# A change to a kernel

A Trainium2 kernel in raw Bass. Each change is traced through the code before it is run; then its result is given, and at the end why.

## The inputs

From the reference program:

~~~python
kernel_name = 'mk_adj_preln_d4_adj_r2_848ea0'
~~~

The reference program's inputs, by name, type and shape:

~~~text
x: float32 [64, 128, 384]
adj: float32 [64, 128, 128]
L0_gnn_Wq: float32 [384, 384]
L0_gnn_bq: float32 [384]
L0_gnn_Wk: float32 [384, 384]
L0_gnn_bk: float32 [384]
L0_gnn_Wv: float32 [384, 384]
L0_gnn_bv: float32 [384]
L0_gnn_beta: float32 []
L1_gnn_W_left: float32 [384, 384]
L1_gnn_b_left: float32 [384]
L1_gnn_W_self: float32 [384, 384]
L1_gnn_b_self: float32 [384]
L1_gnn_W_right: float32 [384, 384]
L1_gnn_b_right: float32 [384]
L1_gnn_gamma: float32 [384]
L1_gnn_beta: float32 [384]
L2_gnn_Wl: float32 [2, 384, 384]
L2_gnn_bl: float32 [2, 384]
L2_gnn_Ws: float32 [2, 384, 384]
L2_gnn_bs: float32 [2, 384]
L2_gnn_Wr: float32 [2, 384, 384]
L2_gnn_br: float32 [2, 384]
L2_gnn_ln_w: float32 [2, 384]
L2_gnn_ln_b: float32 [2, 384]
L3_gnn_Wq: float32 [384, 384]
L3_gnn_Wk: float32 [384, 384]
L3_gnn_Wv: float32 [384, 384]
L3_gnn_bv: float32 [384]
L3_gnn_Wo: float32 [384, 384]
L3_gnn_bo: float32 [384]
~~~

## The kernel

This version passes the check below. Parts that the changes do not touch are left out, as marked.

~~~python
from contextlib import ExitStack
import numpy as np
import concourse.bass as bass
from concourse import mybir
F32 = mybir.dt.float32
F16 = mybir.dt.float16
I32 = mybir.dt.int32
ALU = mybir.AluOpType
ACT = mybir.ActivationFunctionType
AX = mybir.AxisListType
G = 64
P = 128
D = 384
C = D // P
H = 12
HD = D // H
# ... lines 17 to 27 left out
class Turn:
    def __init__(self, eng, phase, t, values=None):
        self.eng, self.phase, self.t, self.values = eng, phase, t, values
# ... lines 31 to 39 left out
    def done(self, k=0, each=1, base=None):
        base = self.phase.base if base is None else base
# ... lines 42 to 54 left out
    def __init__(self, base=0, first=2, last=2, after=0):
        self.base, self.first, self.last, self.after = base, first, last, after
# ... lines 57 to 69 left out
class TwoLayerPhase(Phase):
# ... lines 71 to 79 left out
    def run(self, eng, step):
        for t in range(self.first):
            step(Turn(eng, self, t))
        with eng.Fori(self.first // 2 + 1, G - 1) as i:
            values = {"i": i}
            step(Turn(eng, self, (2, -1), values))
            step(Turn(eng, self, (2, 0), values))
        for t in range(self.tasks - self.last, self.tasks + self.after):
            step(Turn(eng, self, t))
def wait(eng, sem, value):
    if isinstance(value, int) and value <= 0:
        return
    eng.wait_ge(sem, value)
# ... lines 93 to 96 left out
def build(nc, ins, out):
    with ExitStack() as ctx:
        def sb(stack, name, shape, dt=F32):
            return stack.enter_context(nc.sbuf_tensor(name, shape, dt))
        semaphores = {}
        def sem(name):
            if name not in semaphores:
                semaphores[name] = ctx.enter_context(nc.semaphore(name))
            return semaphores[name]
        banks = [ctx.enter_context(nc.psum_tensor(f"bank{b}", [P, 512], F32)) for b in range(8)]
        x = sb(ctx, "x", [P, G, D])
        raw = sb(ctx, "raw_weights", [P, 6, C, D])
        raw_bias = sb(ctx, "raw_bias", [P, 10, D])
# ... lines 110 to 118 left out
        scale = sb(ctx, "weight_scale", [P, 4])
        unscale = sb(ctx, "weight_unscale", [P, 4])
        tables_ready = sem("tables_ready")
        weights_loaded = sem("weights_loaded")
# ... lines 123 to 135 stand in the diff
                self.work = [(k, c) for k in sorted(self.group_of) for c in range(C)]
                self.to_reduce = [(g, n, raw[:, k]) for g, (ms, _) in enumerate(groups) for n, k in enumerate(ms)]
                self.to_reduce += [(g, len(ms), raw_bias[:, bs[0]:bs[-1] + 1]) for g, (ms, bs) in enumerate(groups) if bs]
                self.to_load = [(raw[:, k], src.rearrange("(c p) n -> p c n", p=P)) for k, src in enumerate(matrices)]
                self.to_load += [(raw_bias[:, k] if src.shape[-1] > 1 else raw_bias[:, k, 0:1], src.partition_broadcast(P))
                                 for k, src in enumerate(biases)]
                self.begun = False
            def load(self, sp, number=None):
                for dst, src in self.to_load[:number]:
                    sp.dma_start(dst, src).then_inc(weights_loaded, 16)
                    weights_asked[0] += 16
                del self.to_load[:number]
                self.all_loaded = weights_asked[0]
            def link(self, dve, ins_):
                self.count["chain"] += 1
                ins_.then_inc(w_chain, 1)
                dve.wait_ge(w_chain, self.count["chain"])
            def largest(self, dve, number=None):
# ... lines 154 to 156 left out
                    dve.wait_ge(weights_loaded, self.all_loaded)
                last = None
                for g, n, src in self.to_reduce[:number]:
                    last = dve.tensor_reduce(amax[:, g, n:n + 1], src, AX.XY, ALU.max, apply_absolute_value=True)
# ... lines 161 to 178 stand in the diff
                dve.wait_ge(w_all_max, self.n_prepared + 1)
                self.link(dve, dve.tensor_scalar(pow2[:, :].bitcast(I32), gall[:, :].bitcast(I32), EXPONENT, None,
                                                 ALU.bitwise_and))
                self.link(dve, dve.tensor_scalar(pow2[:, :], pow2[:, :], 2.0 ** -60, None, ALU.max))
                self.link(dve, dve.reciprocal(scale[:, :], pow2[:, :]))
                dve.tensor_scalar(scale[:, :], scale[:, :], TOP, None, ALU.mult)
                dve.tensor_scalar(unscale[:, :], pow2[:, :], 1.0 / TOP, None, ALU.mult).then_inc(w_scaled, 1)
                dve.wait_ge(w_scaled, self.n_prepared + 1)
            def find_largest_of_all(self, pool):
                pool.wait_ge(w_reduced, self.n_prepared + 1)
                pool.partition_all_reduce(gall[:, :], gmax[:, :], P, bass.bass_isa.ReduceOp.max).then_inc(w_all_max, 1)
            def _source(self, n, k, c):
                return banks[n % 6][:, 0:D] if self.transposed else raw[:, k, c]
            def split_low(self, dve):
                for n, (k, c) in enumerate(self.work):
                    dve.wait_ge(w_hi_ready, self.n_split + n + 1)
                    g = self.group_of[k]
                    dve.scalar_tensor_tensor(out=self.w_lo[:, k, c], in0=self._source(n, k, c), scalar=scale[:, g:g + 1],
                                             in1=self.w_hi[:, k, c], op0=ALU.mult, op1=ALU.subtract).then_inc(w_lo_ready, 1)
            def split_high(self, act):
                act.wait_ge(w_scaled, self.n_prepared + 1)
                for n, (k, c) in enumerate(self.work):
# ... lines 201 to 203 left out
                    act.activation(self.w_hi[:, k, c], self._source(n, k, c), ACT.Copy,
                                   scale=scale[:, g:g + 1]).then_inc(w_hi_ready, 1)
            def turn(self, pe):
                pe.wait_ge(weights_loaded, self.all_loaded)
                for n, (k, c) in enumerate(self.work):
                    if n >= 6:
                        pe.wait_ge(w_lo_ready, self.n_split + n - 5)
                    for e in range(C):
                        mm = pe.transpose(banks[n % 6][:, c128(e)], raw[:, k, e, c128(c)], ident[:, :])
                    mm.then_inc(w_turned, 1)
            def bias_rows_high(self, act, rows, parts):
                act.wait_ge(w_scaled, self.n_prepared + 1)
                for n, biases, g in parts:
                    act.activation(rows[:, n:n + len(biases)], raw_bias[:, biases[0]:biases[-1] + 1], ACT.Copy,
                                   scale=scale[:, g:g + 1]).then_inc(w_bias, 1)
                    self.count["bias"] += 1
            def bias_rows_low(self, dve, rows, parts):
                dve.wait_ge(w_bias, self.bias_before + len(parts))
                for n, biases, g in parts:
                    low = rows[32:33, n:n + len(biases)]
                    dve.scalar_tensor_tensor(out=low, in0=raw_bias[32:33, biases[0]:biases[-1] + 1],
                                             scalar=scale[32:33, g:g + 1], in1=low, op0=ALU.mult,
                                             op1=ALU.subtract).then_inc(w_kept, 1)
        def make_tables(pool):
            made = sem("tables_made")
# ... lines 229 to 237 left out
            pool.affine_select(out=ident[:, :], in_=ident[:, :], compare_op=ALU.not_equal, fill=1.0,
                               base=0, pattern=[[-1, P]], channel_multiplier=1)
            pool.affine_select(out=beside[:, 0, :], in_=beside[:, 0, :], compare_op=ALU.is_gt, fill=0.0,
                               base=0, pattern=[[-1, P]], channel_multiplier=1)
            pool.affine_select(out=beside[:, 1, :], in_=beside[:, 1, :], compare_op=ALU.is_gt, fill=0.0,
                               base=0, pattern=[[1, P]], channel_multiplier=-1).then_inc(tables_ready, 1)
        def attention(tag, weights, last_layer, next_weights, extras, bias_rows=None, v_bias=None, minus_beta=None, out_bias=None):
            w_hi, w_lo = weights.w_hi, weights.w_lo
            with ExitStack() as s:
# ... lines 247 to 251 left out
                bias = sb(s, f"{tag}_minus_score_bias", [P, 2, P])
# ... lines 253 to 305 left out
                phase = Phase(G, first=4, after=2) if last_layer else Phase(0, last=4, after=2)
                def hTs(n_, k, c):
                    return hT[0][:, n_.slot(k), c128(c)], hT[1][:, n_.slot(k), c128(c)]
                with nc.Block() as block:
                    @block.sync
                    def _(sp):
# ... lines 312 to 319 left out
                        def write(n_, k):
                            before, ready = n_.done(k - 1, 16, base=0), n_.done(k, base=0)
                            wait_apart(sp, (out_written, before), (result_ready, ready))
                            sp.dma_start(out[n_.graph(k)], result[:, n_.slot(k), :]).then_inc(out_written, 16)
                        def step(n_):
# ... lines 325 to 335 left out
                            if next_weights and isinstance(n_.t, int) and n_.t < 2:
                                weights.ready(sp)
# ... lines 338 to 340 left out
                        phase.run(sp, step)
# ... lines 342 to 344 left out
                    def _(pool):
# ... lines 346 to 350 left out
                        def norm(n_, k):
# ... lines 352 to 355 left out
                            pool.tensor_tensor(ln[:, 1:2], ve[:, 1:2], ln[:, 0:1], ALU.mult).then_inc(ln_ready, 1)
                        def add_to_x(n_, k):
                            wait(pool, attended_ready, n_.done(k))
                            wait(pool, x_done, n_.done(k - 1))
                            pool.tensor_tensor(xsum[:, :], attended[:, :], v_bias[:, :], ALU.add).then_inc(xsum_ready, 1)
# ... lines 361 to 363 left out
                        def add_out_bias(n_, k):
                            wait_apart(pool, (result_ready, n_.done(k - 1, base=0)))
                            pool.tensor_tensor(xsum[:, :], x[:, n_.graph(k), :], out_bias[:, :], ALU.add).then_inc(xsum_ready, 1)
                        def fold_scores(n_):
                            wait(pool, max_ready[C - 1], n_.done())
                            wait(pool, quarter_ready, n_.done(-1, base=0))
                            pool.tensor_tensor(half[:, :, :], scores[:, :, 0:P // 2], scores[:, :, P // 2:P],
                                               ALU.add).then_inc(half_ready, 1)
                            wait(pool, half_ready, n_.done(base=0))
                            wait(pool, ssum_ready, n_.done(-1, base=0))
                            pool.tensor_tensor(quarter[:, :, :], half[:, :, 0:P // 4], half[:, :, P // 4:P // 2],
                                               ALU.add).then_inc(quarter_ready, 1)
                        def step(n_):
                            if isinstance(n_.t, int) and n_.t == 0:
# ... lines 378 to 383 stand in the diff
                            if n_.has(2):
                                norm(n_, 2)
                            if last_layer and n_.has(0):
                                fold_scores(n_)
                        phase.run(pool, step)
                    @block.scalar
                    def _(act):
                        act.preload_act_table(ACT.Exp)
                        act.wait_ge(tables_ready, 1)
                        def normed(n_, k):
                            wait_apart(act, (ln_ready, n_.done(k)), (hT_psum, n_.done(k - 1)))
                            act.activation(h[:, :], x[:, n_.graph(k), :], ACT.Relu, bias=ln[:, 1:2],
                                           scale=ln[:, 0:1]).then_inc(h_ready, 1)
# ... lines 397 to 400 left out
                        def exponents(n_, k, c):
                            wait(act, max_ready[c], n_.done(k))
                            wait(act, pT_psum[c], n_.done(k - 2))
                            for i in range(HC * c, HC * c + HC):
                                last = act.activation(probs[:, n_.slot(k), i, :], scores[:, i, :], ACT.Exp,
                                                      bias=nmax[:, n_.slot(k), i:i + 1], scale=-1.0)
                            last.then_inc(probs_ready[c], 1)
                        def q_split(n_, k):
                            wait(act, q_psum, n_.done(k))
                            act.activation(qT[0][:, :], q_bank[:, 0:D], ACT.Copy, scale=q_unscale[:, 0:1]).then_inc(q_hi, 1)
                        def k_split(n_, k):
                            wait(act, k_psum, n_.done(k))
                            act.activation(kT[0][:, :], k_bank[:, 0:D], ACT.Copy, scale=unscale[:, 1:2]).then_inc(k_hi, 1)
# ... lines 414 to 422 left out
                        def o_split(n_, k):
                            wait(act, oT_psum, n_.done(k, base=0))
# ... lines 425 to 459 left out
                    def _(dve):
# ... lines 461 to 473 left out
                        def drop_masked(n_, k):
                            wait(dve, adj_loaded, n_.done(k, 16))
                            if not last_layer:
                                wait(dve, bias_ready, n_.done(k - 1))
                                dve.tensor_scalar(drop[:, :], adj_tile[:, n_.slot(k), :], 0.0, -MASKED, ALU.is_le,
                                                  ALU.mult).then_inc(drop_ready, 1)
                        def score_bias(n_, k):
                            a = adj_tile[:, n_.slot(k), :]
                            if last_layer:
                                dve.tensor_scalar(bias[:, n_.slot(k), :], a, -1.0, None, ALU.mult).then_inc(bias_ready, 1)
                            else:
                                wait(dve, drop_ready, n_.done(k))
                                dve.scalar_tensor_tensor(out=bias[:, n_.slot(k), :], in0=a, scalar=minus_beta[:, 0:1],
                                                         in1=drop[:, :], op0=ALU.mult, op1=ALU.add).then_inc(bias_ready, 1)
                        def turned_lo(n_, k):
                            wait(dve, hT_hi, n_.done(k))
                            dve.tensor_tensor(hT[1][:, n_.slot(k), :], hT_bank[:, 0:D], hT[0][:, n_.slot(k), :],
                                              ALU.subtract).then_inc(hT_lo, 1)
# ... lines 492 to 503 left out
                        def score_sums(n_, k):
                            wait(dve, quarter_ready, n_.done(k, base=0))
                            dve.tensor_reduce(ssum[:, :], quarter[:, :, :], AX.X, ALU.add).then_inc(ssum_ready, 1)
                        def nonzero_sums(n_, k):
                            wait(dve, ssum_ready, n_.done(k, base=0))
                            dve.tensor_scalar(nonzero[:, :], ssum[:, :], 0.0, None, ALU.not_equal).then_inc(nonzero_ready, 1)
                        def kept_rows(n_, k):
                            wait(dve, nonzero_ready, n_.done(k, base=0))
                            dve.scalar_tensor_tensor(out=keep[:, n_.slot(k), :], in0=nmax[:, n_.slot(k), :], scalar=0.0,
                                                     in1=nonzero[:, :], op0=ALU.not_equal, op1=ALU.max).then_inc(keep_ready, 1)
                        def q_split(n_, k):
                            wait(dve, q_hi, n_.done(k))
                            dve.scalar_tensor_tensor(out=qT[1][:, :], in0=q_bank[:, 0:D], scalar=q_unscale[:, 0:1],
                                                     in1=qT[0][:, :], op0=ALU.mult, op1=ALU.subtract).then_inc(q_lo, 1)
                        def k_split(n_, k):
                            wait(dve, k_hi, n_.done(k))
                            dve.scalar_tensor_tensor(out=kT[1][:, :], in0=k_bank[:, 0:D], scalar=unscale[:, 1:2],
                                                     in1=kT[0][:, :], op0=ALU.mult, op1=ALU.subtract).then_inc(k_lo, 1)
                        def v_split(n_, k):
                            wait(dve, v_hi, n_.done(k))
                            dve.tensor_tensor(v[1][:, n_.slot(k), :, 0:HD], v_bank[:, 0:D].rearrange("p (h e) -> p h e", h=H),
                                              v[0][:, n_.slot(k), :, 0:HD], ALU.subtract).then_inc(v_lo, 1)
                        def p_split(n_, k, c):
                            wait(dve, pT_hi[c], n_.done(k))
                            hs = slice(HC * c, HC * c + HC)
                            dve.tensor_tensor(pT[1][:, hs, :], pT_banks[c][:, :].rearrange("p (h q) -> p h q", h=HC),
                                              pT[0][:, hs, :], ALU.subtract).then_inc(pT_lo[c], 1)
# ... lines 531 to 533 left out
                        def row_scales(n_, k):
                            wait(dve, rsum_ready, n_.done(k))
                            if last_layer:
                                wait(dve, keep_ready, n_.done(k, base=0))
                                dve.scalar_tensor_tensor(out=rnorm[:, :], in0=rsum[:, :], scalar=unscale[:, 2:3],
                                                         in1=keep[:, n_.slot(k), :], op0=ALU.mult, op1=ALU.mult).then_inc(rnorm_ready, 1)
                            else:
                                dve.tensor_scalar(rnorm[:, :], rsum[:, :], unscale[:, 2:3], None, ALU.mult).then_inc(rnorm_ready, 1)
                        def attend(n_, k):
                            wait(dve, rnorm_ready, n_.done(k))
                            wait(dve, oT_psum if last_layer else xsum_ready, n_.done(k - 1, base=0))
                            dve.tensor_tensor(attended[:, :].rearrange("p (h e) -> p h e", h=H), pv[:, :, 0:HD],
                                              rnorm[:, :].unsqueeze(2).to_broadcast([P, H, HD]), ALU.mult).then_inc(attended_ready, 1)
                        def o_split(n_, k):
                            wait(dve, oT_hi, n_.done(k, base=0))
                            dve.tensor_tensor(oT[1][:, :], oT_bank[:, 0:D], oT[0][:, :], ALU.subtract).then_inc(oT_lo, 1)
                        def add_result(n_, k):
                            wait(dve, o_psum, n_.done(k, base=0))
                            wait(dve, xsum_ready, n_.done(k))
                            wait(dve, out_written, n_.done(k - 2, 16, base=0))
                            dve.scalar_tensor_tensor(out=result[:, n_.slot(k), :], in0=o_bank[:, 0:D], scalar=unscale[:, 3:4],
                                                     in1=xsum[:, :], op0=ALU.mult, op1=ALU.add).then_inc(result_ready, 1)
                        def step(n_):
                            if isinstance(n_.t, int) and n_.t == 0:
                                for k in (0, 1):
                                    stats(n_, k)
                                    mean_var(n_, k)
                                    var_eps(n_, k)
                                turned_lo(n_, 0)
                                weights.find_scales(dve)
# ... lines 564 to 572 stand in the diff
                                k_split(n_, 0)
                            if n_.has(-2):
                                row_sums(n_, -2)
                            if n_.has(1):
# ... lines 577 to 606 left out
                            if last_layer and n_.has(-1):
                                kept_rows(n_, -1)
                            if last_layer and n_.has(-2):
                                add_result(n_, -2)
                            if n_.has(-1):
                                for c in range(C):
# ... lines 613 to 621 left out
                    def _(pe):
                        pe.wait_ge(tables_ready, 1)
                        def turn_h(n_, k):
                            wait(pe, hT_lo, n_.done(k - 1))
                            if last_layer:
                                wait(pe, result_ready, n_.done(k - 4, base=0))
# ... lines 628 to 631 left out
                        def project_turned(n_, k, w, bank, ready):
# ... lines 633 to 640 left out
                            mm.then_inc(ready, 1)
                        def project_v(n_, k):
                            wait(pe, v_lo, n_.done(k - 1))
                            if last_layer:
                                wait(pe, oT_lo, n_.done(k - 2, base=0))
                            for c in range(C):
                                mm = three_products(pe, v_bank[:, 0:D], hTs(n_, k, c), (w_hi[:, 2, c], w_lo[:, 2, c]),
                                                    first=c == 0, last=c == C - 1)
                            mm.then_inc(v_psum, 1)
                        def score(n_):
                            wait_apart(pe, (q_lo, n_.done()), (k_lo, n_.done()))
                            for m in range(C):
                                for a, b in ((0, 0), (0, 1), (1, 0)):
                                    for j in range(HC):
                                        rows = slice(HD * j, HD * j + HD)
                                        mm = pe.matmul(s_banks[j][:, c128(m)], qT[a][rows, c128(m)], kT[b][rows, c128(m)],
# ... lines 657 to 663 left out
                        def attend(n_, k):
                            wait(pe, v_lo, n_.done(k))
                            for c in range(C):
# ... lines 667 to 673 left out
                        def turn_o(n_, k):
                            wait(pe, attended_ready, n_.done(k))
                            wait(pe, v_lo, n_.done(k + 1 if n_.has(k + 1) else k))
                            for c in range(C):
                                mm = pe.transpose(oT_bank[:, c128(c)], attended[:, c128(c)], ident[:, :])
                            mm.then_inc(oT_psum, 1)
                        def project_out(n_, k):
                            wait(pe, oT_lo, n_.done(k, base=0))
                            if n_.has(k + 3):
                                wait(pe, hT_lo, n_.done(k + 3))
                            for c in range(C):
                                mm = three_products(pe, o_bank[:, 0:D], (oT[0][:, c128(c)], oT[1][:, c128(c)]),
                                                    (w_hi[:, 3, c], w_lo[:, 3, c]), first=c == 0, last=c == C - 1)
                            mm.then_inc(o_psum, 1)
                        def step(n_):
# ... lines 689 to 698 stand in the diff
                                project_turned(n_, 0, 1, k_bank, k_psum)
                            if n_.has(0):
                                score(n_)
# ... lines 702 to 709 left out
                            if n_.has(0):
                                wait(pe, max_ready[C - 1], n_.done())
                            if n_.has(-1):
                                for c in range(C):
# ... lines 714 to 723 left out
                        phase.run(pe, step)
# ... lines 725 to 732 left out
        def directed(tag, phase, graph_base, weights, extras, bias_rows, tables, next_weights):
            w_hi, w_lo = weights.w_hi, weights.w_lo
            with ExitStack() as s:
# ... lines 736 to 775 left out
                with nc.Block() as block:
                    @block.sync
                    def _(sp):
                        def step(n_):
# ... lines 780 to 783 left out
                            if isinstance(n_.t, int) and 1 <= n_.t < phase.first:
                                weights.ready(sp)
                                next_weights.load(sp, None if n_.t == phase.first - 1 else 2)
                        phase.run(sp, step)
                    @block.gpsimd
                    def _(pool):
                        pool.wait_ge(tables_ready, 1)
                        def norm(n_, k):
# ... lines 792 to 795 left out
                            pool.tensor_tensor(ln[:, 1:2], ve[:, 1:2], ln[:, 0:1], ALU.mult).then_inc(d["ln_ready"], 1)
                        def ctx_norm(n_, k):
# ... lines 798 to 801 left out
                            pool.tensor_tensor(cln[:, 1:2], cve[:, 1:2], cln[:, 0:1], ALU.mult).then_inc(d["cln_ready"], 1)
                        def sides_lo(n_):
                            wait(pool, d["a_hi"], n_.done())
                            pool.tensor_tensor(sidesv[1][:, :, :], sides[:, :, :], sidesv[0][:, :, :],
                                               ALU.subtract).then_inc(d["a_lo"], 1)
                        def right_lo(n_):
                            wait(pool, d["r_hi"], n_.done())
                            pool.tensor_tensor(rightv[1][:, :], right[:, :], rightv[0][:, :], ALU.subtract).then_inc(d["r_lo"], 1)
                        def gain(n_, k):
                            wait(pool, d["o_ready"], n_.done(k))
                            wait(pool, d["tail_ready"], n_.done(k - 1))
                            pool.tensor_tensor(og[:, :], o[:, :], tables[n_.kind(k)][0], ALU.mult).then_inc(d["gained"], 1)
# ... lines 814 to 819 left out
                                    wait(pool, d["x_done"], n_.graph_done(k - 1, graph_base))
                            pool.tensor_tensor(ob[:, :], og[:, :], tables[n_.kind(k)][1], ALU.add).then_inc(d["tail_ready"], 1)
                        def step(n_):
                            if isinstance(n_.t, int) and n_.t == 0:
# ... lines 824 to 829 stand in the diff
                            if n_.has(0):
                                sides_lo(n_)
                                right_lo(n_)
                            if n_.has(-1):
# ... lines 834 to 837 left out
                        phase.run(pool, step)
                    @block.scalar
                    def _(act):
                        act.preload_act_table(ACT.Exp)
                        act.wait_ge(tables_ready, 1)
                        def normed(n_, k):
                            wait_apart(act, (d["ln_ready"], n_.graph_done(k, graph_base)), (d["hT_psum"], n_.done(k - 1)))
                            act.activation(h[:, :], x[:, n_.graph(k), :], ACT.Relu, bias=ln[:, 1:2],
                                           scale=ln[:, 0:1]).then_inc(d["h_ready"], 1)
# ... lines 847 to 849 left out
                        def exponent(n_):
                            wait(act, d["nmax_ready"], n_.done())
                            wait(act, d["den_ready"], n_.done(-1))
                            act.activation(e[:, :], u_bank[:, 0:P], ACT.Exp, bias=nmax[:, 0:1], scale=scalev,
# ... lines 854 to 861 left out
                        def weighted_own(n_):
# ... lines 863 to 865 left out
                            act.activation(own[:, :], s_bank[:, 0:D], ACT.Copy, scale=diag[:, 0:1]).then_inc(d["own_ready"], 1)
                        def norm_ctx(n_, k):
                            wait(act, d["cln_ready"], n_.done(k))
                            wait(act, d["gained"], n_.done(k - 1))
                            act.activation(o[:, :], cx[:, :], ACT.Identity, bias=cln[:, 1:2],
                                           scale=cln[:, 0:1]).then_inc(d["o_ready"], 1)
# ... lines 872 to 902 left out
                    def _(dve):
# ... lines 904 to 909 left out
                        def var_eps(n_, k):
# ... lines 911 to 913 left out
                            dve.tensor_scalar(ve[:, 1:2], mv[:, 0:1], -1.0, None, ALU.mult).then_inc(d["var_ready"], 1)
                        def turned_lo(n_, k):
                            wait(dve, d["hT_hi"], n_.done(k))
                            dve.tensor_tensor(hT[1][:, n_.slot(k), :], hT_bank[:, 0:D], hT[0][:, n_.slot(k), :],
                                              ALU.subtract).then_inc(d["hT_lo"], 1)
                        def row_max(n_):
# ... lines 920 to 922 left out
                            dve.tensor_scalar(nmax[:, :], nraw[:, :], scalev, None, ALU.mult).then_inc(d["nmax_ready"], 1)
# ... lines 924 to 932 left out
                        def denominator(n_):
                            dve.scalar_tensor_tensor(out=den[:, :], in0=zsum[:, :], scalar=1e-10, in1=tsum[:, :],
                                                     op0=ALU.mult, op1=ALU.add).then_inc(d["den_ready"], 1)
                        def scaled_denominator(n_):
                            wait(dve, d["den_ready"], n_.done())
                            g = group[n_.kind()]
                            dve.tensor_scalar(scaled_den[:, :], den[:, :], scale[:, g:g + 1], None,
                                              ALU.mult).then_inc(d["scaled_den_ready"], 1)
                        def scaled_eps(n_):
                            wait(dve, d["scaled_den_ready"], n_.done())
                            dve.scalar_tensor_tensor(out=eps[:, :], in0=scaled_den[:, :], scalar=EPS_LN, in1=scaled_den[:, :],
                                                     op0=ALU.mult, op1=ALU.mult).then_inc(d["eps_ready"], 1)
                        def part_sides(n_):
                            wait(dve, d["a_lo"], n_.done(-1))
                            wait(dve, d["eT_psum"], n_.done())
                            dve.tensor_tensor(sides[:, :, :], e_bank[:, 0:P].unsqueeze(1).to_broadcast([P, 2, P]),
                                              beside[:, :, :], ALU.mult).then_inc(d["a_sum"], 1)
                        def left_lo(n_):
                            wait(dve, d["l_hi"], n_.done())
                            dve.tensor_tensor(leftv[1][:, :], left[:, :], leftv[0][:, :], ALU.subtract).then_inc(d["l_lo"], 1)
                        def biased(n_, psum_sem, sum_sem, lo_sem, full, bank, bias):
                            wait(dve, psum_sem, n_.done())
                            wait(dve, lo_sem, n_.done(-1))
                            dve.tensor_tensor(full[:, :], bank[:, 0:D], bias, ALU.add).then_inc(sum_sem, 1)
# ... lines 957 to 967 left out
                        def context_var_eps(n_, k):
# ... lines 969 to 972 left out
                            dve.tensor_scalar(cve[:, 1:2], cmv[:, 0:1], -1.0, None, ALU.mult).then_inc(d["cvar_ready"], 1)
# ... lines 974 to 978 left out
                        def step(n_):
                            stats_ahead = n_.has(2) and n_.kind(2) != "second"
                            if isinstance(n_.t, int) and n_.t == 0:
                                for k in (0, 1):
                                    stats(n_, k)
                                    mean_var(n_, k)
# ... lines 985 to 992 stand in the diff
                                row_max(n_)
                            if n_.has(-1):
                                context_stats(n_, -1)
# ... lines 996 to 1020 left out
                            if isinstance(n_.t, int) and n_.t >= phase.tasks - phase.last:
                                next_weights.largest(dve, 1 if n_.has(0) else 2)
                        phase.run(dve, step)
                    @block.tensor
                    def _(pe):
# ... lines 1026 to 1042 left out
                        def project(n_, part, bank, ready):
# ... lines 1044 to 1053 left out
                            mm.then_inc(ready, 1)
                        def step(n_):
                            if isinstance(n_.t, int) and n_.t == 0:
                                turn_h(n_, 0)
                                weights.turn(pe)
                                weights.ready(pe)
# ... lines 1060 to 1078 left out
                        phase.run(pe, step)
        def names(prefix, *rest):
            return [ins[f"{prefix}_gnn_{r}"] for r in rest]
        W0 = Weights(names("L0", "Wq", "Wk", "Wv"), names("L0", "bq", "bk", "bv", "beta"),
# ... lines 1083 to 1088 left out
        W3 = Weights(names("L3", "Wq", "Wk", "Wv", "Wo"), names("L3", "bv", "bo"), [([k], []) for k in range(4)], True)
        with ExitStack() as s:
            w_hi, w_lo = (sb(s, f"L0_w_{a}", [P, 3, C, D], F16) for a in ("hi", "lo"))
            bias_rows = sb(s, "L0_bias_rows", [P, 2, D], F16)
# ... lines 1093 to 1105 stand in the diff
        for tag, phase, base, weights, next_weights, kinds in (
                ("L1", Phase(0, first=4, last=6, after=2), 0, W1, W2, ("only",)),
                ("L2", TwoLayerPhase(G, first=3, last=3, after=2), G, W2, W3, ("first", "second"))):
            with ExitStack() as s:
                w_hi, w_lo = (sb(s, f"{tag}_w_{a}", [P, 3 * len(kinds), C, D], F16) for a in ("hi", "lo"))
                bias_rows = sb(s, f"{tag}_bias_rows", [P, len(kinds), D], F16)
                kept_rows = sb(s, f"{tag}_gain_offset_biases", [P, len(kinds), 4, D])
# ... lines 1113 to 1139 stand in the diff
                    mm = three_products(pe, banks[6][:, 0:D], (bvT16[0][:, c, :], bvT16[1][:, c, :]),
# ... lines 1141 to 1155 stand in the diff
        "L2_gnn_ln_w", "L2_gnn_ln_b", "L3_gnn_Wq", "L3_gnn_Wk", "L3_gnn_Wv", "L3_gnn_bv", "L3_gnn_Wo", "L3_gnn_bo"]
def kernel(**inputs):
    import concourse.bacc as bacc
    from concourse.bass_utils import run_bass_kernel_spmd
# ... lines 1160 to 1171 left out
~~~

## The check

Each version is built for the chip and then run in the instruction-level simulator with its race detector on. The run must end, and the outputs must be finite and agree with the reference within bounds. A version can fail by a data race, a semaphore race, a deadlock, NaN or inf, wrong values, a read of memory that it has not written, or a refusal by the build. The simulator fills memory that was never written with NaN and refuses most reads of bytes that still belong to an earlier tile.

## Change 1, to the kernel above

~~~diff
--- before.py
+++ after.py
@@ -123,13 +123,13 @@
         weights_asked = [0]
         w_chain, w_reduced, w_all_max, w_scaled = sem("w_chain"), sem("w_reduced"), sem("w_all_max"), sem("w_scaled")
         w_turned, w_hi_ready, w_lo_ready = sem("w_turned"), sem("w_hi"), sem("w_lo")
-        w_bias, w_kept = sem("w_bias"), sem("w_kept")
+        w_bias, w_kept, w_kept_by_pool = sem("w_bias"), sem("w_kept"), sem("w_kept_by_pool")
         def wait_apart(eng, *awaited):
             eng.wait_ge(tables_ready, 1)
             for semaphore, value in awaited:
                 wait(eng, semaphore, value)
         class Weights:
-            count = {"phases": 0, "turned": 0, "split": 0, "chain": 0, "kept": 0, "bias": 0}
+            count = {"phases": 0, "turned": 0, "split": 0, "chain": 0, "kept": 0, "kept_by_pool": 0, "bias": 0}
             def __init__(self, matrices, biases, groups, transposed):
                 self.matrices, self.biases, self.groups, self.transposed = matrices, biases, groups, transposed
                 self.group_of = {k: g for g, (ms, _) in enumerate(groups) for k in ms}
@@ -161,18 +161,21 @@
                 del self.to_reduce[:number]
                 if last:
                     self.link(dve, last)
-            def begin(self, w_hi, w_lo, keeps):
+            def begin(self, w_hi, w_lo, keeps, keeps_of_pool):
                 self.w_hi, self.w_lo = w_hi, w_lo
                 self.n_prepared, self.n_turned, self.n_split = (self.count[k] for k in ("phases", "turned", "split"))
                 self.count["phases"] += 1
                 self.count["split"] += len(self.work)
                 self.count["turned"] += len(self.work) if self.transposed else 0
                 self.count["kept"] += keeps
+                self.count["kept_by_pool"] += keeps_of_pool
+                self.all_kept_by_pool = self.count["kept_by_pool"]
                 self.bias_before = self.count["bias"]
                 self.all_split, self.all_kept = self.count["split"], self.count["kept"]
             def ready(self, eng):
                 eng.wait_ge(w_lo_ready, self.all_split)
                 eng.wait_ge(w_kept, self.all_kept)
+                eng.wait_ge(w_kept_by_pool, self.all_kept_by_pool)
             def find_scales(self, dve):
                 self.largest(dve)
                 dve.tensor_reduce(gmax[:, :], amax[:, :, :], AX.X, ALU.max).then_inc(w_reduced, 1)
@@ -378,6 +381,8 @@
                                 norm(n_, 0)
                                 norm(n_, 1)
                                 weights.find_largest_of_all(pool)
+                                if "pool" in extras:
+                                    extras["pool"](pool)
                                 weights.ready(pool)
                             if n_.has(-2):
                                 (add_out_bias if last_layer else add_to_x)(n_, -2)
@@ -564,9 +569,12 @@
                                 dve.tensor_scalar(q_unscale[:, :], unscale[:, 0:1], -float((D if last_layer else HD) ** -0.5),
                                                   None, ALU.mult).then_inc(setup, 1)
                                 turned_lo(n_, 1)
+                                extras["dve_before"](dve)
                                 weights.split_low(dve)
                                 dve.wait_ge(setup, setups)
-                                extras["dve"](dve)
+                                if "dve_after" in extras:
+                                    extras["dve_after"](dve)
+                                weights.ready(dve)
                                 drop_masked(n_, 0)
                                 score_bias(n_, 0)
                                 q_split(n_, 0)
@@ -689,10 +697,12 @@
                             if isinstance(n_.t, int) and n_.t == 0:
                                 turn_h(n_, 0)
                                 turn_h(n_, 1)
+                                if "pe_before" in extras:
+                                    extras["pe_before"](pe)
                                 if weights.transposed:
                                     weights.turn(pe)
-                                if "pe" in extras:
-                                    extras["pe"](pe)
+                                if "pe_after" in extras:
+                                    extras["pe_after"](pe)
                                 weights.ready(pe)
                                 pe.wait_ge(setup, setups)
                                 project_turned(n_, 0, 0, q_bank, q_psum)
@@ -824,6 +834,7 @@
                                 norm(n_, 0)
                                 norm(n_, 1)
                                 weights.find_largest_of_all(pool)
+                                extras["pool"](pool)
                                 weights.ready(pool)
                             if n_.has(-1):
                                 ctx_norm(n_, -1)
@@ -985,8 +996,9 @@
                                     var_eps(n_, k)
                                 turned_lo(n_, 0)
                                 weights.find_scales(dve)
+                                extras["dve_before"](dve)
                                 weights.split_low(dve)
-                                extras["dve"](dve)
+                                weights.ready(dve)
                             if n_.has(-1):
                                 context(n_, -1)
                             if n_.has(0):
@@ -1093,13 +1105,13 @@
             v_bias = sb(s, "L0_bias_v", [P, D])
             minus_beta = sb(s, "L0_minus_beta", [P, 1])
             rows_of = [(0, [0], 0), (1, [1], 1)]
-            def keep_biases(dve):
-                W0.bias_rows_low(dve, bias_rows, rows_of)
-                dve.tensor_copy(v_bias[:, :], raw_bias[:, 2]).then_inc(w_kept, 1)
-                dve.tensor_scalar(minus_beta[:, :], raw_bias[:, 3, 0:1], -1.0, None, ALU.mult).then_inc(w_kept, 1)
-                dve.wait_ge(w_kept, W0.all_kept)
-            W0.begin(w_hi, w_lo, 4)
-            extras = {"dve": keep_biases, "act": lambda act: W0.bias_rows_high(act, bias_rows, rows_of)}
+            def keep_v_bias(pool):
+                pool.tensor_copy(v_bias[:, :], raw_bias[:, 2]).then_inc(w_kept_by_pool, 1)
+                pool.tensor_scalar(minus_beta[:, :], raw_bias[:, 3, 0:1], -1.0, None, ALU.mult).then_inc(w_kept_by_pool, 1)
+            W0.begin(w_hi, w_lo, 2, 2)
+            extras = {"act": lambda act: W0.bias_rows_high(act, bias_rows, rows_of),
+                      "dve_before": lambda dve: W0.bias_rows_low(dve, bias_rows, rows_of),
+                      "pool": keep_v_bias}
             attention("L0", W0, False, W1, extras, bias_rows=bias_rows, v_bias=v_bias, minus_beta=minus_beta)
         for name in d:
             d[name] = sem(f"dg_{name}")
@@ -1113,27 +1125,35 @@
                 rows_of = [(n, [5 * n + 1], n) for n in range(len(kinds))]
                 def bias_rows_high(act, weights=weights, rows=bias_rows, rows_of=rows_of):
                     weights.bias_rows_high(act, rows, rows_of)
-                def keep_biases(dve, weights=weights, rows=bias_rows, rows_of=rows_of, kept=kept_rows):
+                def bias_rows_low(dve, weights=weights, rows=bias_rows, rows_of=rows_of):
                     weights.bias_rows_low(dve, rows, rows_of)
-                    for n in range(len(rows_of)):
-                        dve.tensor_copy(kept[:, n, 0:2], raw_bias[:, 5 * n + 3:5 * n + 5]).then_inc(w_kept, 1)
+                def keep_rows(pool, number=len(kinds), kept=kept_rows):
+                    for n in range(number):
+                        pool.tensor_copy(kept[:, n, 0:2], raw_bias[:, 5 * n + 3:5 * n + 5]).then_inc(w_kept_by_pool, 1)
                         for m, b in ((2, 0), (3, 2)):
-                            dve.tensor_scalar(kept[:, n, m], raw_bias[:, 5 * n + b], scale[:, n:n + 1], None,
-                                              ALU.mult).then_inc(w_kept, 1)
-                    dve.wait_ge(w_kept, weights.all_kept)
-                weights.begin(w_hi, w_lo, 4 * len(kinds))
-                directed(tag, phase, base, weights, {"dve": keep_biases, "act": bias_rows_high}, bias_rows,
+                            pool.tensor_scalar(kept[:, n, m], raw_bias[:, 5 * n + b], scale[:, n:n + 1], None,
+                                               ALU.mult).then_inc(w_kept_by_pool, 1)
+                weights.begin(w_hi, w_lo, len(kinds), 3 * len(kinds))
+                extras = {"act": bias_rows_high, "dve_before": bias_rows_low, "pool": keep_rows}
+                directed(tag, phase, base, weights, extras, bias_rows,
                          {kind: [kept_rows[:, n, m] for m in range(4)] for n, kind in enumerate(kinds)}, next_weights)
         with ExitStack() as s:
             w_hi, w_lo = (sb(s, f"L3_w_{a}", [P, 4, C, D], F16) for a in ("hi", "lo"))
             out_bias = sb(s, "L3_out_bias", [P, D])
             bvT16 = [sb(s, f"L3_bvT_{a}", [P, C, P], F16) for a in ("hi", "lo")]
             bv_turned, bv_split, bv_summed = sem("bv_turned"), sem("bv_split"), sem("bv_summed")
-            W3.begin(w_hi, w_lo, 1)
-            def multiply_v_bias(pe):
+            W3.begin(w_hi, w_lo, 1, 0)
+            def turn_v_bias(pe):
                 for c in range(C):
                     mm = pe.transpose(banks[6][:, c128(c)], raw_bias[:, 0, c128(c)], ident[:, :])
                 mm.then_inc(bv_turned, 1)
+            def split_v_bias(dve):
+                dve.wait_ge(bv_turned, 1)
+                turned_bv = banks[6][:, 0:D].rearrange("p (c q) -> p c q", c=C)
+                dve.tensor_copy(bvT16[0][:, :, :], turned_bv).then_inc(bv_split, 1)
+                dve.wait_ge(bv_split, 1)
+                dve.tensor_tensor(bvT16[1][:, :, :], turned_bv, bvT16[0][:, :, :], ALU.subtract).then_inc(bv_split, 1)
+            def multiply_v_bias(pe):
                 pe.wait_ge(bv_split, 2)
                 pe.wait_ge(w_lo_ready, W3.all_split)
                 for c in range(C):
@@ -1141,15 +1161,12 @@
                                         (w_hi[:, 3, c], w_lo[:, 3, c]), first=c == 0, last=c == C - 1)
                 mm.then_inc(bv_summed, 1)
             def keep_out_bias(dve):
-                dve.wait_ge(bv_turned, 1)
-                turned_bv = banks[6][:, 0:D].rearrange("p (c q) -> p c q", c=C)
-                dve.tensor_copy(bvT16[0][:, :, :], turned_bv).then_inc(bv_split, 1)
-                dve.wait_ge(bv_split, 1)
-                dve.tensor_tensor(bvT16[1][:, :, :], turned_bv, bvT16[0][:, :, :], ALU.subtract).then_inc(bv_split, 1)
                 dve.wait_ge(bv_summed, 1)
                 dve.scalar_tensor_tensor(out=out_bias[:, :], in0=banks[6][:, 0:D], scalar=unscale[:, 3:4],
                                          in1=raw_bias[:, 1], op0=ALU.mult, op1=ALU.add).then_inc(w_kept, 1)
-            attention("L3", W3, True, None, {"dve": keep_out_bias, "pe": multiply_v_bias}, out_bias=out_bias)
+            extras = {"pe_before": turn_v_bias, "dve_before": split_v_bias, "pe_after": multiply_v_bias,
+                      "dve_after": keep_out_bias}
+            attention("L3", W3, True, None, extras, out_bias=out_bias)
 _INS = ["x", "adj", "L0_gnn_Wq", "L0_gnn_bq", "L0_gnn_Wk", "L0_gnn_bk", "L0_gnn_Wv", "L0_gnn_bv", "L0_gnn_beta",
         "L1_gnn_W_left", "L1_gnn_b_left", "L1_gnn_W_self", "L1_gnn_b_self", "L1_gnn_W_right", "L1_gnn_b_right",
         "L1_gnn_gamma", "L1_gnn_beta", "L2_gnn_Wl", "L2_gnn_bl", "L2_gnn_Ws", "L2_gnn_bs", "L2_gnn_Wr", "L2_gnn_br",
~~~

### Trace

1. The diff, in order.
- Semaphores: `w_kept_by_pool` and a count entry of the same name are added.
- `begin` and `ready`: `begin` takes `keeps_of_pool` and records `all_kept_by_pool`; `ready` gains a third wait.
- Attention, Pool: after `find_largest_of_all`, an optional `extras["pool"]`.
- Attention, DVE: `extras["dve_before"]` precedes `split_low`; `dve_after` is optional; `weights.ready(dve)` is added.
- Attention, PE: `pe_before` precedes `weights.turn`; `pe_after` follows it.
- Directed, Pool: `extras["pool"](pool)` between `find_largest_of_all` and `ready`.
- Directed, DVE: `dve_before` moves ahead of `split_low`, followed by `ready`.
- L0: `v_bias` and `minus_beta` are now written by Pool.
- L1/L2: `kept_rows` is written by Pool, reading `raw_bias` and `scale`.
- L3: the v-bias turn and split come earlier, in `banks[6]`, `bvT16`, `bv_turned` and `bv_split`.

2. Counts. Pool keeps: L0 has two increments (copy, tensor_scalar) against `begin(…, 2, 2)`. L1 runs `number=1`: one copy and two scalings, 3, against `3 * 1`. L2 runs `number=2`, giving 6. Cumulative targets are 2, 5, 11, and 11 again for L3. DVE keeps: L0 has two entries in `rows_of`, so 2; L1 has 1; L2 has 2; L3 has 1 from `keep_out_bias`. Targets are 2, 3, 5, 6. All agree with the printed increments, so no wait in `ready` is set above what is produced. Pool and DVE use separate semaphores, so neither can fill the other's count.

3. L0, Pool keeps. Do `raw_bias[:, 2]` and `raw_bias[:, 3, 0:1]` hold loaded data? `find_largest_of_all` waits `w_reduced >= 1`. DVE increments that only after `largest`, which contains `dve.wait_ge(weights_loaded, self.all_loaded)`, and the reduction of `amax`. The load is therefore ordered before Pool's reads, through DVE. The destinations are read by DVE (`minus_beta` in `score_bias`) after the new `weights.ready(dve)`, and by Pool (`v_bias` in `add_to_x`) after `weights.ready(pool)`, which waits 2. The operands are SBUF, which Pool can access. The overwrite of `raw_bias` by the next load follows `weights.ready(sp)`, which now includes Pool's count. L0 closes.

4. L1, Pool keeps. The sequence on Pool at t = 0 is `norm`, `norm`, `weights.find_largest_of_all(pool)`, `extras["pool"](pool)`, `weights.ready(pool)`.
For L1 `n_prepared` is 1, as L0 was phase 0.
Pool waits `w_reduced >= 2`, runs `partition_all_reduce(gall…)`, which increments `w_all_max` to 2, then enters `keep_rows`.
First instruction: `pool.tensor_copy(kept[:, 0, 0:2], raw_bias[:, 3:5])`. It reads only `raw_bias`, ordered as in step 3.
Second: `pool.tensor_scalar(kept[:, 0, 2], raw_bias[:, 0], scale[:, 0:1], None, ALU.mult)`. This reads `scale`.

5. Who writes `scale`, and is that ordered before step 4's read? In `find_scales` DVE executes `dve.wait_ge(w_all_max, self.n_prepared + 1)`, that is 2, which Pool's reduction has just met. It then runs two linked instructions on `pow2`, the linked `dve.reciprocal(scale[:, :], pow2[:, :])`, and `dve.tensor_scalar(scale[:, :], scale[:, :], TOP, …)`. Completion is signalled by `w_scaled`, to 2.
The question is whether Pool waits for `w_scaled >= 2`. Its waits after the reduction are none until `weights.ready(pool)`, which stands after `keep_rows`. `keep_rows` is printed whole and holds no wait. `find_largest_of_all` is printed whole and holds only the `w_reduced` wait. In the other direction, nothing makes DVE's writes wait for Pool's `keep_rows`: DVE needs `w_all_max` only, and the reduction precedes `keep_rows`.

6. Could an earlier wait cover it? Pool's `norm` calls follow DVE's variance work, which comes before `find_scales`. `w_reduced` is likewise incremented before `scale` is rewritten. ACT obeys the rule with `act.wait_ge(w_scaled, self.n_prepared + 1)` in both `split_high` and `bias_rows_high`, but that orders ACT, not Pool. The Trainium skill's architecture overview says engines run in parallel and synchronise only through semaphores, with unsynchronised access to one memory being a real hazard. The previous `keep_biases` ran on DVE after `find_scales`, whose last line waits `w_scaled`; that cover went with the move.
So in L1 the two `scale[:, 0:1]` reads by Pool and the two DVE writes of all of `scale` are unordered. In L2 the same happens with `scale[:, 0:1]` and `scale[:, 1:2]`, `n_prepared` = 2. L0 wrote `scale` earlier, so the bytes are not unwritten: a late write would give Pool finite, stale scales.

7. The move of `bias_rows_low` ahead of `split_low`. It waits `w_bias`, incremented by ACT's `bias_rows_high`. In directed, `weights.turn(pe)` with 9 tasks in L1 waits `w_lo_ready` from n = 6, and `split_low` now comes after `bias_rows_low`. If ACT ran all of `split_high` before `extras["act"]`, a ring ACT → PE → DVE → ACT would form. The ACT step's order is left out, so this stays open and carries no verdict. Also, `keep_rows` and `scale` come ahead of that point: DVE reaches `bias_rows_low` only after it has written `scale`.

8. DVE scale reads in `bias_rows_low`: `find_scales` ended with `dve.wait_ge(w_scaled, …)`. These are ordered. The `low` rows are read after `w_bias` says ACT has written them.

9. L3. `turn_v_bias` now runs before `weights.turn`, whose first line is the `weights_loaded` wait. Is `raw_bias[:, 0]` loaded? W3 is loaded by SP in L2 at t = 1 and 2. DVE calls `next_weights.largest(dve, …)` in L2's last tasks, with a `weights_loaded` wait under a condition that is left out. L3's `turn_h(n_, 1)` waits `hT_lo >= 1` from later DVE work, which would carry the order. That appears to close through DVE, not certainly.
`split_v_bias` waits `bv_turned`, then `bv_split` before its subtraction. `multiply_v_bias` waits `bv_split >= 2` before overwriting `banks[6]`, and `keep_out_bias` waits `bv_summed`. The chain runs forward. Whether `banks[6]` doubles as `hT_bank` is left out.

10. Ranking. The unordered read of `scale` by Pool against DVE's `reciprocal` and `tensor_scalar` in L1 needs no unseen line, and no ordering edge exists on any schedule. It is met at L1's start, ahead of the possible ring of step 7 and of anything in L3. Stale gains would be a consequence seen only in the final values, after the race detector has spoken. The forecast is a data race on `scale` between Pool's `keep_rows` and DVE's `find_scales`.

Verdict before the run: it fails with a data race (chance of passing: 4 in 100).

### Result

The version failed with a data race.

~~~text
RaceCondition: Single-core race (core 0)
WRITE(weight_scale) without proper synchronization with prior op READ(weight_scale) which is Pool instruction #287, but this WRITE is only synchronized with Pool instructions through #283.
Prior Instruction I-2756 :  PL TensorScalarPtr out=[dt.float32@L1_gain_offset_biases_set+1152:[[1536, 128], [1, 384]]] in=[dt.float32@raw_bias_set+768:[[3840, 128], [1, 384]], dt.float32@weight_scale_set:[[4, 128], [1, 1]]] op0=AluOpType.mult reverse0=False op1=AluOpType.bypass reverse1=False apply_transpose=False is_tensor_scalar_addr=False is_scalar_tensor_tensor=False is_tensor_tensor_scan=False negate_second_output=False  update:S[w_kept_by_pool]++1
Current Instruction I-3368 : DVE Reciprocal wait:S[w_chain]>=12 out=[dt.float32@weight_scale_set:[[4, 128], [1, 4]]] in=[dt.float32@pow2_set:[[4, 128], [1, 4]]]  update:S[w_chain]++1
~~~

## Trying a fix

Step 5 found this: Pool #287 is the `keep_rows` scaling into `L1_gain_offset_biases`, and the DVE `Reciprocal` rewriting `weight_scale` knows Pool only through #283. Pool must wait for this phase's `w_scaled` before reading; a wait inside `keep_rows` serves L1 and L2 alike.

~~~diff
--- before.py
+++ after.py
@@ -1128,5 +1128,6 @@
                 def bias_rows_low(dve, weights=weights, rows=bias_rows, rows_of=rows_of):
                     weights.bias_rows_low(dve, rows, rows_of)
-                def keep_rows(pool, number=len(kinds), kept=kept_rows):
+                def keep_rows(pool, weights=weights, number=len(kinds), kept=kept_rows):
+                    pool.wait_ge(w_scaled, weights.n_prepared + 1)
                     for n in range(number):
                         pool.tensor_copy(kept[:, n, 0:2], raw_bias[:, 5 * n + 3:5 * n + 5]).then_inc(w_kept_by_pool, 1)
~~~

The wait orders both DVE writes of `scale` before every Pool read in L1 and L2. The next `w_scaled` increment needs a later Pool reduction, so the count is safe. The reduction precedes the wait, and DVE needs nothing from `keep_rows` to finish `find_scales`, so no cycle is added. The remaining risk is the ring of step 7, which rests on ACT's unprinted order, and the L3 bank use; both are probably sound. Chance of passing: 88 in 100.

The patched version passed the check.

The pass confirms that the `w_scaled` wait closes the race in L1 and L2; the patched version was not run on a chip. The patch cures the fault and keeps Pool's share of the work. It gives up a little overlap: the first `pool.tensor_copy`, which reads no `scale`, now waits too. The wait could stand after that copy. The forecast's "probably sound" on ACT's order and L3's banks was a guess at left-out lines.

## Why change 1 failed

The deciding rule comes from the Trainium skill's architecture overview: engines run in parallel, and unsynchronised access to one memory is a real hazard. Before the change, these reads ran on DVE in `keep_biases`, behind the `w_scaled` wait that ends `find_scales`. A chip would therefore be at risk of wrongly scaled biases too (not run).

The trace in hindsight. The trace's forecast was right, and steps 4 to 6 decided it. Step 10's "Stale gains" is wrong: only the bias rows m = 2 and m = 3 are multiplied by `scale`, while `kept[:, n, 0:2]`, whose first row `gain` reads, is a plain copy of `raw_bias`. Step 7 also puts `keep_rows` ahead of `bias_rows_low`, but in the failing version no printed edge orders Pool's keeps before it; of the two, only DVE's own writes of `scale` are sure to come first.

Step 9 says `turn_h(n_, 1)` carries `hT_lo >= 1`. L3's phase is `Phase(G, …)` and `done` takes `self.phase.base`, so a base of 64 enters; the value is likely 65, as the rest of `done` is left out.

Step 3 leaned on a `weights_loaded` wait whose condition is left out. The lines behind the doubts of steps 7 and 9 are unchanged in the patched version, which passed, so in the simulator neither the ring nor the early L3 turn fails.

To carry over. When instructions move from the engine that produces an operand to another engine, list the producer's waits and order that stay behind, and check that the new engine's read is ordered after the operand's last write, and that the next write of the operand is ordered after the read.
